# A change to a kernel

A Trainium2 kernel in raw Bass. Each change is traced through the code before it is run; then its result is given, and at the end why.

## The inputs

From the reference program:

~~~python
kernel_name = 'mk_xattn_ffn_d1_seqx_r8_6cf414'
~~~

The reference program's inputs, by name, type and shape:

~~~text
x: float32 [2, 512, 128]
ctx_1024: float32 [2, 77, 128]
L0_xattn_Wq: float32 [128, 128]
L0_xattn_bq: float32 [128]
L0_xattn_Wk: float32 [128, 128]
L0_xattn_bk: float32 [128]
L0_xattn_Wv: float32 [128, 128]
L0_xattn_bv: float32 [128]
L0_ffn_gate_w: float32 [128, 8]
L0_ffn_gate_b: float32 [8]
L0_ffn_w1: float32 [8, 128, 512]
L0_ffn_b1: float32 [8, 512]
L0_ffn_w2: float32 [8, 512, 128]
L0_ffn_b2: float32 [8, 128]
~~~

## The kernel

This version passes the check below. Parts that the changes do not touch are left out, as marked.

~~~python
from contextlib import ExitStack
import concourse.bass as bass
from concourse import mybir
F32 = mybir.dt.float32
BF16 = mybir.dt.bfloat16
F16 = mybir.dt.float16
U32 = mybir.dt.uint32
I32 = mybir.dt.int32
ALU = mybir.AluOpType
ACT = mybir.ActivationFunctionType
AX_X = mybir.AxisListType.X
P = 128
EPS = 1e-5
LOG_TINY = -87.33654
BIG = 4096.0
def xattn_moe_kernel(nc, x, ctx_in, Wq, bq, Wk, bk, Wv, bv, gate_w, gate_b, w1, b1, w2, b2, out):
    B, SQ, D = x.shape
    SKV = ctx_in.shape[1]
    E, _, H = w1.shape
    N = B * SQ
    I = SQ // P
    T = B * I
    S = E - 1
    J = S + T
    C = H // P
    SCALE = 1.0 / float(D) ** 0.5
    EXT = D + E
    ROW = EXT + 2
    RING = 8
    LOG_I, LOG_T, LOG_SQ = (n.bit_length() - 1 for n in (I, T, SQ))
    assert D == P and H == C * P and SKV <= P and B == 2 and E == 8 and T == S + 1
    assert (I, T, SQ) == (1 << LOG_I, 1 << LOG_T, 1 << LOG_SQ)
    rows_dram = nc.dram_tensor("token_rows", [N, ROW], F32).ap()
    with ExitStack() as ctx:
        def sb(name, shape, dt=F32):
            return ctx.enter_context(nc.sbuf_tensor(name, shape, dt))
        def sem(name):
            return ctx.enter_context(nc.semaphore(name))
        bank = [ctx.enter_context(nc.psum_tensor(f"bank{i}", [P, 512], F32)) for i in range(8)]
        x_sb = sb("x_sb", [P, B, I, EXT])
        ctx_sb = sb("ctx_sb", [SKV, B, D])
        wq_sb, wk_sb, wv_sb = sb("wq_sb", [P, D]), sb("wk_sb", [P, D]), sb("wv_sb", [P, D])
        bq_sb, bk_sb, bv_sb = sb("bq_sb", [P, 1]), sb("bk_sb", [P, 1]), sb("bv_sb", [1, D])
        bv_col = sb("bv_col", [P, 1])
        gw_sb, gb_sb = sb("gw_sb", [P, E]), sb("gb_sb", [P, E])
# ... lines 46 to 49 left out
        ident = sb("ident", [P, P])
        centre = sb("centre", [P, P])
        before = sb("before", [P, P], BF16)
# ... lines 53 to 66 left out
        score_w = sb("score_w", [P, B, SKV + E])
        bq_share = sb("bq_share", [P, 1])
        vT, v_sb = sb("vT", [P, B, SKV]), sb("v_sb", [SKV, B, EXT])
        stats, mv, varp, rstd = sb("stats", [P, T, 6]), sb("mv", [P, T, 2]), sb("varp", [P, T]), sb("rstd", [P, T])
        std = sb("std", [P, T])
        shift, mean_n = sb("shift", [P, T]), sb("mean_n", [P, T])
        xn, xT = sb("xn", [P, B, I, D]), sb("xT", [P, B, I, P])
        p_sb, pn_sb = sb("p_sb", [P, B, I, SKV]), sb("pn_sb", [P, B, I, SKV])
        smax, nsmax, ssum, sinv = (sb(n, [P, B, I]) for n in ("smax", "nsmax", "ssum", "sinv"))
        pT = sb("pT", [SKV, B, I, P])
        rows = sb("rows", [P, B, I, ROW])
        stats2, mv2, varp2, rstd2 = (sb("stats2", [P, T, 6]), sb("mv2", [P, T, 2]), sb("varp2", [P, T]),
# ... lines 79 to 111 left out
        x_loaded = [sem(f"x_loaded{b}") for b in range(B)]
        ctx_loaded, wq_loaded, wk_loaded, wv_loaded = (sem(n) for n in (
            "ctx_loaded", "wq_loaded", "wk_loaded", "wv_loaded"))
        bk_loaded, gate_loaded, experts_loaded, b1_loaded = (sem(n) for n in (
            "bk_loaded", "gate_loaded", "experts_loaded", "b1_loaded"))
        bq_share_ready = sem("bq_share_ready")
        bq_loaded, gw_loaded, bv_col_loaded = sem("bq_loaded"), sem("gw_loaded"), sem("bv_col_loaded")
        b2_loaded = sem("b2_loaded")
        expert0_loaded = sem("expert0_loaded")
        pool_chain, dve_chain = sem("pool_chain"), sem("dve_chain")
        ident_ready, consts_ready, centre_ready, ones_bf_ready, ones_row_ready, warm_ready = (sem(n) for n in (
            "ident_ready", "consts_ready", "centre_ready", "ones_bf_ready", "ones_row_ready", "warm_ready"))
        ctxT_ps, wqT_ps, kT_ps, sw_ps, vT_ps, v_ps, gwc_ps = (sem(n) for n in (
            "ctxT_ps", "wqT_ps", "kT_ps", "sw_ps", "vT_ps", "v_ps", "gwc_ps"))
        ctxT_ready, wqT_ready, kT_ready, gwc_ready, score_w_ready, vT_ready, v_ready = (sem(n) for n in (
            "ctxT_ready", "wqT_ready", "kT_ready", "gwc_ready", "score_w_ready", "vT_ready", "v_ready"))
        var_ready, rstd_ready, shift_ready = sem("var_ready"), sem("rstd_ready"), sem("shift_ready")
        act_xn_ready, dve_xn_ready, xT_ps, xT_ready = sem("act_xn_ready"), sem("dve_xn_ready"), sem("xT_ps"), sem("xT_ready")
        s_ps, max_ready, p_ready, pT_ps, pT_ready = (sem(n) for n in (
            "s_ps", "max_ready", "p_ready", "pT_ps", "pT_ready"))
        pn_ready, x1_ps, stats_ready = sem("pn_ready"), sem("x1_ps"), sem("stats_ready")
        xg_ready, x1_ready, zd_ready, ez_ready = (sem(n) for n in ("xg_ready", "x1_ready", "zd_ready", "ez_ready"))
# ... lines 134 to 150 left out
        x_dram = x.rearrange("b (p i) d -> b p i d", i=I)
        rows_store = rows_dram.rearrange("(p t) c -> p t c", t=T)
        out_dram = out.rearrange("b s d -> (b s) d")
        s_bank = [bank[0], bank[1]]
        pT_bank, xT_bank = [[bank[2], bank[0]], [bank[3], bank[1]]], [[bank[6], bank[7]], [bank[4], bank[5]]]
        def s_tile(b, i, n=SKV + E):
            return s_bank[b][:, i * (SKV + E):i * (SKV + E) + n]
        def x1_tile(b, i):
            return bank[4 + 2 * b + i // 2][:, (i % 2) * EXT:(i % 2 + 1) * EXT]
        def expert_of(engine, j):
            return None if j < S else engine.value_load(table[0:1, j - S:j - S + 1], min_val=0, max_val=E - 1)
        def w1_of(j, c):
            return (w1_sb[:, j + 1] if j < S else w1_more[:, j - S])[:, c * P:(c + 1) * P]
        def w2_of(j, e, c):
            return w2_sb[:, j + 1, c, :] if j < S else w2_sb[:, bass.ds(e, 1), c, :].rearrange("p a d -> p (a d)")
        def b1_of(j, e, c):
            return b1T[:, j + 1, c:c + 1] if j < S else b1T[:, bass.ds(e, 1), c:c + 1].rearrange("p a c -> p (a c)")
        def b2_of(j, e):
            return b2_wide[:, j + 1, :] if j < S else b2_wide[:, bass.ds(e, 1), :].rearrange("p a d -> p (a d)")
        xsT_bank = [bank[6], bank[0]]
        act_h_bank, dve_h_bank = [bank[4], bank[2]], [bank[5], bank[3]]
        y_bank = [bank[7], bank[1]]
        HALF = C // 2
        ACT_XN = 1
        POOL_HOT, ACT_HOT = 3, 2
        GATHER_ORDER = [1, 2, 3, 0] + list(range(4, RING))
        ACT_FIRST, DVE_FIRST, FIRST_ORDER = (3, 4, 1, 2), (0, 5, 6, 7), (3, 0, 4, 1, 5, 2, 6, 7)
        WARM_START, WARM_CTX, WARM_ROUTER, WARM_RANK, WARM_FIRST = 28, 9, 80, 44, 3
        block = ctx.enter_context(nc.Block())
        @block.sync
        def _(sp):
            sp.dma_start(x_sb[:, 0, :, 0:D], x_dram[0]).then_inc(x_loaded[0], 16)
            sp.dma_start(x_sb[:, 1, :, 0:D], x_dram[1]).then_inc(x_loaded[1], 16)
            sp.dma_start(bk_sb[:, :], bk.rearrange("(d a) -> d a", a=1)).then_inc(bk_loaded, 16)
            sp.dma_start(bq_sb[:, :], bq.rearrange("(d a) -> d a", a=1)).then_inc(bq_loaded, 16)
            sp.dma_start(gw_sb[:, :], gate_w).then_inc(gw_loaded, 16)
            sp.dma_start(bv_col[:, :], bv.rearrange("(d a) -> d a", a=1)).then_inc(bv_col_loaded, 16)
            sp.dma_start(bv_sb[:, :], bv.rearrange("(a d) -> a d", a=1)).then_inc(wv_loaded, 16)
            sp.dma_start(gb_sb[:, :], gate_b.rearrange("(a e) -> a e", a=1).to_broadcast([P, E])).then_inc(gate_loaded, 16)
            sp.dma_start(b1_sb[:, :], b1.rearrange("e (c q) -> (e c) q", q=P)).then_inc(b1_loaded, 16)
            for lo_e, hi_e in ((1, E // 2), (E // 2, E)):
                sp.dma_start(w1_sb[:, lo_e:hi_e], w1[lo_e:hi_e].rearrange("e d h -> d e h")).then_inc(experts_loaded, 16)
                for e in range(lo_e, hi_e):
                    sp.dma_start(w2_sb[:, e], w2[e].rearrange("(c p) d -> p c d", p=P)).then_inc(experts_loaded, 16)
            sp.dma_start(b2_wide[:, :, :], b2.rearrange("e d -> (e d)").rearrange("(a f) -> a f", a=1)
                         .to_broadcast([P, E * D])).then_inc(b2_loaded, 16)
            for b in range(B):
                sp.wait_ge(x1_ready, 2 * (b + 1))
                sp.dma_start(rows_store[:, b * I:(b + 1) * I, 0:EXT], rows[:, b, :, 0:EXT]).then_inc(rows_stored, 16)
            sp.wait_ge(means_ready, B)
            sp.wait_ge(rows_ready, 1)
            sp.dma_start(rows_store[:, :, EXT:], rows[:, :, :, EXT:].rearrange("p b i c -> p (b i) c")).then_inc(rows_stored, 16)
            sp.dma_start(w1_sb[:, 0], w1[0]).then_inc(expert0_loaded, 16)
            sp.dma_start(w2_sb[:, 0], w2[0].rearrange("(c p) d -> p c d", p=P)).then_inc(expert0_loaded, 16)
            sp.wait_ge(table_ready, 1)
            tiles = sp.value_load(table[0:1, T:T + 1], min_val=T, max_val=J)
            def copy_w1(k):
                e = sp.value_load(table[0:1, k:k + 1], min_val=0, max_val=E - 1)
                sp.dma_start(w1_more[:, k, :], w1_sb[:, bass.ds(e, 1), :].rearrange("p a h -> p (a h)")).then_inc(
                    w1_copied[k], 16)
            sp.wait_ge(experts_loaded, 16 * (2 + S))
            sp.wait_ge(expert0_loaded, 32)
            sp.wait_ge(gathered[1], 16)
            copy_w1(0)
            with ExitStack() as more:
                for j in range(T, J):
                    more.enter_context(sp.If(tiles > j))
                    copy_w1(j - S)
            sp.wait_ge(y_stored, 16 * T)
            with ExitStack() as more:
                for j in range(T, J):
                    more.enter_context(sp.If(tiles > j))
                    sp.wait_ge(late_stored[j - T], 16)
        @block.gpsimd
        def _(pool):
            made = [0]
            def step(ins):
                made[0] += 1
                ins.then_inc(pool_chain, 1)
            step(pool.memset(ident[:, :], 0.0))
            pool.memset(ones_bf[:, :], 1.0).then_inc(ones_bf_ready, 1)
# ... lines 232 to 244 left out
            def inverse_root(src, dst, b, at):
                pool.wait_ge(var_ready, at)
                t = slice(b * I, (b + 1) * I)
                pool.tensor_tensor(dst[:, t], src[:, t], half[:, :], ALU.pow).then_inc(rstd_ready, 1)
            for b in range(B):
                inverse_root(varp, rstd, b, b + 1)
# ... lines 251 to 268 left out
            pool.tensor_tensor(rows[:, :, :, EXT + 1], weighted[:, :].rearrange("p (b i) -> p b i", b=B),
                               inv_esum[:, :].rearrange("p (b i) -> p b i", b=B), ALU.mult).then_inc(rows_ready, 1)
            pool.wait_ge(lo_ready, 1)
            for t in range(T - POOL_HOT, T):
                ins = pool.tensor_scalar(lo_hot[:, t, :], lo_iota[:, :], lo[:, t:t + 1], None, ALU.is_equal)
            ins.then_inc(pool_hot_ready, 1)
            def gather(j):
                pool.indirect_dma_start(gat[:, j, :], None, rows_dram,
                                        bass.IndirectOffsetOnAxis(src_row[:, j:j + 1], 0)).then_inc(gathered[j % RING], 16)
            def scatter(j):
                pool.wait_ge(y_ready, j + 1)
                pool.indirect_dma_start(out_dram, bass.IndirectOffsetOnAxis(dst_row[:, j:j + 1], 0), y_sb[:, j, :], None,
                                        bounds_check=N - 1, oob_is_err=False).then_inc(
                                            y_stored if j < T else late_stored[j - T], 16)
            pool.wait_ge(rows_stored, 16 * (B + 1))
# ... lines 284 to 289 left out
            def gather_ahead(j):
                pool.wait_ge(gathered[j % RING], 16 * (j // RING))
                gather(j)
# ... lines 293 to 305 left out
        def _(act):
            act.wait_ge(warm_ready, 1)
            act.activation(warm[:, :], warm[:, :], ACT.Exp)
            act.dma_start(ctx_sb[:, :, :], ctx_in.rearrange("b s d -> s b d")).then_inc(ctx_loaded, 16)
            act.dma_start(wk_sb[:, :], Wk).then_inc(wk_loaded, 16)
            act.dma_start(wq_sb[:, :], Wq).then_inc(wq_loaded, 16)
            act.dma_start(wv_sb[:, :], Wv).then_inc(wv_loaded, 16)
            act.wait_ge(ctxT_ps, 1)
            act.copy(ctxT[:, :, :], bank[0][:, 0:B * SKV].rearrange("p (b s) -> p b s", b=B)).then_inc(ctxT_ready, 1)
            act.wait_ge(bq_loaded, 16)
            act.mul(bq_share[:, :], bq_sb[:, :], 1.0 / D).then_inc(bq_share_ready, 1)
            act.wait_ge(kT_ps, 1)
            act.wait_ge(bk_loaded, 16)
            act.activation(kT[:, :, :], bank[2][:, 0:B * SKV].rearrange("p (b s) -> p b s", b=B), ACT.Identity,
                           bias=bk_sb[:, 0:1]).then_inc(kT_ready, 1)
            act.wait_ge(bq_share_ready, 1)
            act.wait_ge(wqT_ps, 1)
            act.activation(wqT[:, :], bank[1][:, 0:P], ACT.Identity, bias=bq_share[:, 0:1]).then_inc(wqT_ready, 1)
            def evict_pairs(b, to, banks, rows_n, done, ready):
                for h in range(I // 2):
                    act.wait_ge(done, 2 * b + h + 1)
                    act.copy(to[:, b, 2 * h:2 * h + 2], banks[b][h][0:rows_n, 0:2 * P]
                             .rearrange("p (i q) -> p i q", i=2)).then_inc(ready, 1)
            def normalize(b):
                act.wait_ge(x_loaded[b], 16)
                act.wait_ge(shift_ready, b + 1)
                for i in range(ACT_XN):
                    t = b * I + i
                    act.activation(xn[:, b, i], x_sb[:, b, i, 0:D], ACT.Identity, bias=shift[:, t:t + 1],
                                   scale=rstd[:, t:t + 1]).then_inc(act_xn_ready, 1)
            normalize(0)
            act.wait_ge(sw_ps, 1)
            act.copy(score_w[:, :, 0:SKV], bank[3][:, 0:B * SKV].rearrange("p (b s) -> p b s", b=B)).then_inc(
                score_w_ready, 1)
            evict_pairs(0, xT, xT_bank, P, xT_ps, xT_ready)
            normalize(1)
            act.wait_ge(vT_ps, 1)
            act.wait_ge(bv_col_loaded, 16)
            act.activation(vT[:, :, :], bank[2][:, 0:B * SKV].rearrange("p (b s) -> p b s", b=B), ACT.Identity,
                           bias=bv_col[:, 0:1]).then_inc(vT_ready, 1)
            evict_pairs(1, xT, xT_bank, P, xT_ps, xT_ready)
            def exp_scores(b):
                act.wait_ge(max_ready, b + 1)
                for i in range(I):
                    act.activation(p_sb[:, b, i], s_tile(b, i, SKV), ACT.Exp, bias=nsmax[:, b, i:i + 1], scale=SCALE,
                                   accum_out=ssum[:, b, i:i + 1]).then_inc(p_ready, 1)
            exp_scores(0)
            exp_scores(1)
            evict_pairs(0, pT, pT_bank, SKV, pT_ps, pT_ready)
            evict_pairs(1, pT, pT_bank, SKV, pT_ps, pT_ready)
            for k in range(2 * B):
                act.wait_ge(stats_ready, k + 1)
                act.copy(rows[:, k // 2, k % 2 * 2:k % 2 * 2 + 2, 0:EXT],
                         bank[4 + k][:, 0:2 * EXT].rearrange("p (i d) -> p i d", i=2)).then_inc(x1_ready, 1)
            act.wait_ge(neg_mean_ready, 1)
            for t in range(T):
                act.wait_ge(x1_ready, t // 2 + 1)
                act.activation(centred[:, t, :], rows[:, t // I, t % I, 0:D], ACT.Identity,
                               bias=neg_mean[:, t:t + 1]).then_inc(centred_ready, 1)
            act.wait_ge(zd_ready, 1)
            act.activation(ez[:, :, :], zd[:, :, :], ACT.Exp).then_inc(ez_ready, 1)
            act.wait_ge(consts_ready, 1)
            act.wait_ge(lo_f_ready, 1)
            mine = range(T - POOL_HOT - ACT_HOT, T - POOL_HOT)
            for t in mine:
                act.activation(away[:, t, :], lo_iota[:, :], ACT.Abs, bias=lo_f[:, t:t + 1], scale=-1.0).then_inc(away_ready, 1)
            for k, t in enumerate(mine):
                act.wait_ge(away_ready, k + 1)
                act.activation(lo_hot[:, t, :], away[:, t, :], ACT.Relu, bias=1.0, scale=-1.0).then_inc(act_hot_ready, 1)
            def copy_xsT(j):
                act.wait_ge(xsT_ps, j + 1)
                act.copy(xsT[:, j % 2], xsT_bank[j % 2][:, 0:P]).then_inc(xsT_ready, 1)
            def relu_half(j):
                e = expert_of(act, j)
                act.wait_ge(act_h_ps, j + 1)
                for c in range(HALF):
                    act.activation(hT[:, j % 2, c], act_h_bank[j % 2][:, c * P:(c + 1) * P], ACT.Relu,
                                   bias=b1_of(j, e, c)).then_inc(act_h_ready, 1)
            act.wait_ge(own_scale_ready, 1)
            act.wait_ge(act_hot_ready, ACT_HOT)
            for t in ACT_FIRST:
                if t not in mine:
                    act.wait_ge(hot_ready, 1)
                act.mul(first_hot[:, t, :], lo_hot[:, t, :], own_scale[:, t:t + 1]).then_inc(act_first_ready, 1)
            act.wait_ge(table_ready, 1)
            tiles = act.value_load(table[0:1, T:T + 1], min_val=T, max_val=J)
# ... lines 392 to 411 left out
        def _(dve):
            made = [0]
            def step(ins):
                made[0] += 1
                ins.then_inc(dve_chain, 1)
                return made[0]
            def settled(at=None):
                dve.wait_ge(dve_chain, made[0] if at is None else at)
            def over_e(a, n=E):
                return a.unsqueeze(2).to_broadcast([a.shape[0], a.shape[1], n])
            def over_t(a, n=T):
                return a.unsqueeze(1).to_broadcast([a.shape[0], n, a.shape[1]])
            def variance(src, b, stats, mv, varp):
                for i in range(I):
                    last = step(dve.bn_stats(stats[:, b * I + i, :], src(i)))
                for i in range(I):
                    settled(last - I + 1 + i)
                    step(dve.bn_aggr(mv[:, b * I + i, :], stats[:, b * I + i, :]))
                settled()
                t = slice(b * I, (b + 1) * I)
                dve.tensor_scalar(varp[:, t], mv[:, t, 1], EPS, None, ALU.add).then_inc(var_ready, 1)
            def row_shift(b):
                ts = slice(b * I, (b + 1) * I)
                dve.wait_ge(rstd_ready, b + 1)
                step(dve.tensor_tensor(mean_n[:, ts], mv[:, ts, 0], rstd[:, ts], ALU.mult))
                settled()
                dve.tensor_scalar(shift[:, ts], mean_n[:, ts], -1.0, 1.0, ALU.mult, ALU.add).then_inc(shift_ready, 1)
            def normalize(t):
                dve.tensor_scalar(xn[:, t // I, t % I], x_sb[:, t // I, t % I, 0:D], rstd[:, t:t + 1], shift[:, t:t + 1],
                                  ALU.mult, ALU.add).then_inc(dve_xn_ready, 1)
            dve.memset(warm[:, :], 0.0).then_inc(warm_ready, 1)
            for b in range(B):
                dve.wait_ge(x_loaded[b], 16)
                variance(lambda i: x_sb[:, b, i, 0:D], b, stats, mv, varp)
            row_shift(0)
            dve.wait_ge(shift_ready, 1)
            for t in range(ACT_XN, I):
                normalize(t)
            dve.wait_ge(gwc_ps, 1)
            dve.tensor_copy(score_w[:, :, SKV:], over_t(bank[4][:, 0:E], B)).then_inc(gwc_ready, 1)
            row_shift(1)
            std_at = step(dve.tensor_tensor(std[:, :], varp[:, :], rstd[:, :], ALU.mult))
            dve.wait_ge(shift_ready, 2)
            for t in range(I + ACT_XN, T):
                normalize(t)
            def row_max(b):
                dve.wait_ge(s_ps, b + 1)
                step(dve.tensor_reduce(smax[:, b], s_bank[b][:, 0:I * (SKV + E)].rearrange(
                    "p (i s) -> p i s", i=I)[:, :, 0:SKV], AX_X, ALU.max))
                settled(std_at)
                dve.tensor_tensor(x_sb[:, b, :, D:], s_bank[b][:, 0:I * (SKV + E)].rearrange(
                    "p (i s) -> p i s", i=I)[:, :, SKV:], over_e(std[:, b * I:(b + 1) * I]), ALU.mult).then_inc(xg_ready, 1)
                settled()
                dve.tensor_scalar(nsmax[:, b], smax[:, b], -SCALE, None, ALU.mult).then_inc(max_ready, 1)
            def softmax(b):
                dve.wait_ge(p_ready, I * (b + 1))
                step(dve.reciprocal(sinv[:, b], ssum[:, b]))
                settled()
                dve.tensor_tensor(pn_sb[:, b], p_sb[:, b], over_e(sinv[:, b], SKV), ALU.mult).then_inc(pn_ready, 1)
            row_max(0)
            row_max(1)
            softmax(0)
            dve.wait_ge(v_ps, 1)
            dve.tensor_copy(v_sb[:, :, :], bank[3][0:SKV, 0:B * EXT].rearrange("p (b d) -> p b d", b=B))
            dve.tensor_copy(b1T[:, :, :], bank[3][:, B * EXT:B * EXT + E * C].rearrange("p (e c) -> p e c", c=C)).then_inc(v_ready, 1)
            softmax(1)
            def first_stats(k):
                t = 2 * k
                dve.wait_ge(x1_ps, k + 1)
                dve.bn_stats(stats2[:, t, :], x1_tile(t // I, t % I)[:, 0:D])
            def second_stats(k):
                t = 2 * k + 1
                dve.bn_stats(stats2[:, t, :], x1_tile(t // I, t % I)[:, 0:D]).then_inc(stats_ready, 1)
            def pair_mean(k):
                dve.wait_ge(stats_ready, k + 1)
                for t in (2 * k, 2 * k + 1):
                    at = step(dve.bn_aggr(mv2[:, t, :], stats2[:, t, :]))
                return at
            def batch_variance(b, means_at):
                settled(means_at)
                ts = slice(b * I, (b + 1) * I)
                dve.tensor_scalar(varp2[:, ts], mv2[:, ts, 1], EPS, None, ALU.add).then_inc(var_ready, 1)
            for k in range(2):
                first_stats(k)
# ... lines 496 to 506 left out
            def normalized_logits(b):
                dve.wait_ge(x1_ready, 2 * (b + 1))
                dve.wait_ge(rstd_ready, B + b + 1)
                ts = slice(b * I, (b + 1) * I)
                return step(dve.tensor_tensor(zr[:, ts, :], rows[:, b, :, D:EXT], over_e(rstd2[:, ts], E), ALU.mult))
            def logits(b, zr_at):
                ts = slice(b * I, (b + 1) * I)
                settled(zr_at)
                return step(dve.tensor_tensor(z[:, ts, :], zr[:, ts, :], over_t(gb_sb[:, :], I), ALU.add))
            def best_of(b, z_at):
                settled(z_at)
                return [step(dve.max(top[:, t, :], z[:, t, :])) for t in range(b * I, (b + 1) * I)]
            def indices(t, top_ready_at):
                settled(top_ready_at)
                return step(dve.max_index(top_at[:, t, :], top[:, t, :], z[:, t, :]))
            def keep_means(b):
                dve.tensor_copy(rows[:, b, :, EXT], mv2[:, b * I:(b + 1) * I, 0]).then_inc(means_ready, 1)
            zr_at = normalized_logits(0)
            dve.tensor_scalar(neg_mean[:, :], mv2[:, :, 0], -1.0, None, ALU.mult).then_inc(neg_mean_ready, 1)
            z_at = logits(0, zr_at)
            keep_means(0)
# ... lines 528 to 538 left out
            step(dve.tensor_tensor(gap[:, :], top[:, :, 1], top[:, :, 0], ALU.subtract))
            dve.tensor_tensor(zd[:, :, :], top[:, :, :], over_e(top[:, :, 0], 8), ALU.subtract).then_inc(zd_ready, 1)
            settled()
            step(dve.scalar_tensor_tensor(out=second[:, :], in0=gap[:, :], scalar=LOG_TINY, in1=top_at[:, :, 1],
                                          op0=ALU.is_gt, op1=ALU.mult))
            settled()
            dve.tensor_tensor(pick[:, :], second[:, :], top_at[:, :, 0], ALU.max).then_inc(pick_ready, 1)
            dve.wait_ge(pick_ready, 1)
            dve.tensor_tensor(chosen[:, 0:T, :], over_t(e_iota[:, :]), over_e(pick[:, :]),
# ... lines 548 to 598 left out
            def scale_one_hot(t):
                dve.tensor_scalar(first_hot[:, t, :], lo_hot[:, t, :], own_scale[:, t:t + 1], None, ALU.mult).then_inc(
                    dve_first_ready, 1)
# ... lines 602 to 623 left out
            settled()
            dve.tensor_tensor(dst_row[:, :], part_pb[:, :], part_ie[:, :], ALU.add).then_inc(dst_ready, 1)
            def scale_rows(j):
                dve.wait_ge(gathered[j % RING], 16 * (j // RING + 1))
                dve.tensor_scalar(xs[:, j % 2], gat[:, j, 0:D], gat[:, j, EXT:EXT + 1], gat[:, j, EXT + 1:EXT + 2], ALU.subtract,
                                  ALU.mult).then_inc(xs_ready, 1)
            def relu_half(j):
                e = expert_of(dve, j)
                dve.wait_ge(dve_h_ps, j + 1)
                for c in range(HALF, C):
                    dve.tensor_scalar(hT[:, j % 2, c], dve_h_bank[j % 2][:, (c - HALF) * P:(c - HALF + 1) * P],
                                      b1_of(j, e, c), 0.0, ALU.add, ALU.max).then_inc(dve_h_ready, 1)
            def add_b2(j):
                e = expert_of(dve, j)
                if j >= 2:
                    dve.wait_ge(y_ready, j - 1)
                if j == 0:
                    dve.wait_ge(gathered[0], 16)
                dve.tensor_tensor(xb2[:, j % 2], gat[:, j, 0:D], b2_of(j, e), ALU.add).then_inc(xb2_ready, 1)
            def add_residual(j):
                dve.wait_ge(xb2_ready, j + 1)
                dve.wait_ge(y_ps, j + 1)
                dve.tensor_tensor(y_sb[:, j, :], y_bank[j % 2][:, 0:D], xb2[:, j % 2], ALU.add).then_inc(y_ready, 1)
            def step_and_next(j):
                if j == 0:
# ... lines 649 to 676 left out
            def finish(j):
                add_b2(j - 1)
                add_residual(j - 2)
                relu_half(j)
                add_b2(j)
                add_residual(j - 1)
                add_residual(j)
# ... lines 684 to 689 left out
        def _(pe):
            def keep_warm(n, to):
                for _ in range(n):
                    pe.matmul(to[:, 0:P], ones_bf[:, :], ones_bf[:, :], start=True, stop=True)
            pe.wait_ge(ones_bf_ready, 1)
            keep_warm(WARM_START, bank[7])
            pe.wait_ge(ident_ready, 1)
            pe.wait_ge(ctx_loaded, 16)
            for b in range(B):
                ins = pe.transpose(bank[0][:, b * SKV:(b + 1) * SKV], ctx_sb[:, b, :], ident[0:SKV, 0:SKV])
            ins.then_inc(ctxT_ps, 1)
            keep_warm(WARM_CTX, bank[7])
            pe.wait_ge(wk_loaded, 16)
            pe.wait_ge(ctxT_ready, 1)
            ctxT_all = ctxT[:, :, :].rearrange("p b s -> p (b s)")
            pe.matmul(bank[2][:, 0:B * SKV], wk_sb[:, :], ctxT_all, start=True, stop=True).then_inc(kT_ps, 1)
            pe.wait_ge(centre_ready, 1)
            pe.wait_ge(wq_loaded, 16)
            pe.matmul(bank[1][:, 0:P], wq_sb[:, :], centre[:, :], start=True, stop=True).then_inc(wqT_ps, 1)
            pe.wait_ge(gw_loaded, 16)
            pe.matmul(bank[4][:, 0:E], centre[:, :], gw_sb[:, :], start=True, stop=True).then_inc(gwc_ps, 1)
            def transpose_x(b):
                for i in range(I):
                    if i < ACT_XN:
                        pe.wait_ge(act_xn_ready, b * ACT_XN + i + 1)
                    else:
                        pe.wait_ge(dve_xn_ready, b * (I - ACT_XN) + i - ACT_XN + 1)
                    ins = pe.transpose(xT_bank[b][i // 2][:, i % 2 * P:(i % 2 + 1) * P], xn[:, b, i], ident[:, :])
                    if i % 2 == 1:
                        ins.then_inc(xT_ps, 1)
            pe.wait_ge(kT_ready, 1)
            pe.wait_ge(wqT_ready, 1)
            pe.matmul(bank[3][:, 0:B * SKV], wqT[:, :], kT[:, :, :].rearrange("p b s -> p (b s)"),
                      start=True, stop=True).then_inc(sw_ps, 1)
            transpose_x(0)
            def score_pair(b, h):
                pe.wait_ge(xT_ready, 2 * b + h + 1)
                for i in (2 * h, 2 * h + 1):
                    ins = pe.matmul(s_tile(b, i), xT[:, b, i], score_w[:, b], start=True, stop=True)
                if h == I // 2 - 1:
                    ins.then_inc(s_ps, 1)
            pe.wait_ge(wv_loaded, 32)
            pe.matmul(bank[2][:, 0:B * SKV], wv_sb[:, :], ctxT_all, start=True, stop=True).then_inc(vT_ps, 1)
            v_bank = bank[3]
            def values(b):
                o = v_bank[0:SKV, b * EXT:b * EXT + D]
                pe.matmul(o, ctxT[:, b, :], wv_sb[:, :], start=True, stop=False)
                pe.matmul(o, ones_row[:, 0:SKV], bv_sb[:, :], start=False, stop=True)
            pe.wait_ge(ones_row_ready, 1)
            pe.wait_ge(gwc_ready, 1)
            pe.wait_ge(score_w_ready, 1)
            values(0)
            score_pair(0, 0)
            transpose_x(1)
            score_pair(0, 1)
            score_pair(1, 0)
            score_pair(1, 1)
            values(1)
            pe.wait_ge(vT_ready, 1)
            for b in range(B):
                pe.matmul(v_bank[0:SKV, b * EXT + D:(b + 1) * EXT], vT[:, b, :], score_w[:, b, SKV:],
                          start=True, stop=True)
            pe.wait_ge(b1_loaded, 16)
            pe.transpose(v_bank[:, B * EXT:B * EXT + E * C], b1_sb[:, :], ident[0:E * C, 0:E * C]).then_inc(v_ps, 1)
            def transpose_p(b):
                pe.wait_ge(pn_ready, b + 1)
                for i in range(I):
                    ins = pe.transpose(pT_bank[b][i // 2][0:SKV, i % 2 * P:(i % 2 + 1) * P], pn_sb[:, b, i], ident[:, :])
                    if i % 2 == 1:
                        ins.then_inc(pT_ps, 1)
            def add_x(b):
                pe.wait_ge(xg_ready, b + 1)
                for i in range(I):
                    pe.matmul(x1_tile(b, i), ident[:, :], x_sb[:, b, i, :], start=i % 2 == 0, stop=False,
                              skip_group_check=True)
            def attend_pair(b, h):
                pe.wait_ge(pT_ready, 2 * b + h + 1)
                for i in (2 * h, 2 * h + 1):
                    ins = pe.matmul(x1_tile(b, i), pT[:, b, i], v_sb[:, b], start=False, stop=True, skip_group_check=True)
                ins.then_inc(x1_ps, 1)
            add_x(0)
            transpose_p(0)
            add_x(1)
            pe.wait_ge(v_ready, 1)
            attend_pair(0, 0)
            transpose_p(1)
# ... lines 776 to 788 left out
            pe.matmul(rank, before[:, :], chosen[:, :, :].rearrange("p t e -> p (t e)"), start=False, stop=True,
                      skip_group_check=True).then_inc(rank_ps, 1)
            keep_warm(WARM_RANK, bank[0])
            pe.wait_ge(hot_ready, 1)
            pe.wait_ge(pool_hot_ready, 1)
            pe.wait_ge(act_hot_ready, ACT_HOT)
            for t in range(T):
                ins = pe.matmul(bank[3][:, 0:2 * J], lo_hot[:, t, :], hit[:, t].rearrange("p a j -> p (a j)"),
                                start=t == 0, stop=t == T - 1)
            ins.then_inc(slot_ps, 1)
            pe.wait_ge(centred_ready, T)
            for k, t in enumerate(FIRST_ORDER):
# ... lines 801 to 804 left out
                ins = pe.matmul(xsT_bank[0][:, 0:P], centred[:, t, :], first_hot[:, t, :], start=k == 0, stop=k == T - 1)
            ins.then_inc(xsT_ps, 1)
            def turn_x(j):
                pe.wait_ge(xs_ready, j)
                pe.transpose(xsT_bank[j % 2][:, 0:P], xs[:, j % 2], ident[:, :]).then_inc(xsT_ps, 1)
            def layer1(j):
                if j >= S:
                    pe.wait_ge(w1_copied[j - S], 16)
                pe.wait_ge(xsT_ready, j + 1)
                for c in range(C):
                    to, at, done = ((act_h_bank, c, act_h_ps) if c < HALF else (dve_h_bank, c - HALF, dve_h_ps))
                    ins = pe.matmul(to[j % 2][:, at * P:(at + 1) * P], w1_of(j, c), xsT[:, j % 2], start=True, stop=True)
                    if c in (HALF - 1, C - 1):
                        ins.then_inc(done, 1)
            def layer2(j):
                e = expert_of(pe, j)
# ... lines 821 to 824 left out
                for c in range(C):
# ... lines 826 to 830 left out
                    if j == 0 and c == HALF - 1:
                        turn_x(1)
                ins.then_inc(y_ps, 1)
            def step_and_next(j):
                if j == 0:
# ... lines 836 to 863 left out
_INS = ['x', 'ctx_1024', 'L0_xattn_Wq', 'L0_xattn_bq', 'L0_xattn_Wk', 'L0_xattn_bk', 'L0_xattn_Wv', 'L0_xattn_bv',
        'L0_ffn_gate_w', 'L0_ffn_gate_b', 'L0_ffn_w1', 'L0_ffn_b1', 'L0_ffn_w2', 'L0_ffn_b2']
def kernel(**inputs):
# ... lines 867 to 872 left out
    for name in _INS:
        a = _np.ascontiguousarray(inputs[name])
        arrays[f"in_{name}"] = a
        args.append(nc.dram_tensor(f"in_{name}", a.shape, _mybir.dt.from_np(a.dtype), kind="ExternalInput").ap())
    shape = inputs['x'].shape
    args.append(nc.dram_tensor("out_0", shape, _mybir.dt.float32, kind="ExternalOutput").ap())
# ... lines 879 to 882 left out
~~~

## The check

Each version is built for the chip and then run in the instruction-level simulator with its race detector on. The run must end, and the outputs must be finite and agree with the reference within bounds. A version can fail by a data race, a semaphore race, a deadlock, NaN or inf, wrong values, a read of memory that it has not written, or a refusal by the build. The simulator fills memory that was never written with NaN and refuses most reads of bytes that still belong to an earlier tile. The race detector takes semaphore waits and drains, with what follows from them, as order. Queue order serves between TensorE's matmuls and transposes, except in the row-tile case below; on another engine it does not order a compute instruction's write after an earlier compute instruction's read, whatever the distance. It also counts as data races, when nothing orders them, two engines on one PSUM bank and 32-partition quadrant, reads included; two matmuls from different row tiles of one tiling mode into one bank and quadrant; and two Pool instructions in which different Q7 cores both read or both write the same 16 partitions, the cores being counted from each operand's start partition. A wait on an engine's compute instruction covers its earlier compute instructions. Most reads of SBUF or PSUM bytes last written under another tensor's name are refused, padding included.

## Change 1, to the kernel above

~~~diff
--- before.py
+++ after.py
@@ -37,7 +37,7 @@
         def sem(name):
             return ctx.enter_context(nc.semaphore(name))
         bank = [ctx.enter_context(nc.psum_tensor(f"bank{i}", [P, 512], F32)) for i in range(8)]
-        x_sb = sb("x_sb", [P, B, I, EXT])
+        x_sb, xg = sb("x_sb", [P, B, I, D]), sb("xg", [P, B, I, E])
         ctx_sb = sb("ctx_sb", [SKV, B, D])
         wq_sb, wk_sb, wv_sb = sb("wq_sb", [P, D]), sb("wk_sb", [P, D]), sb("wv_sb", [P, D])
         bq_sb, bk_sb, bv_sb = sb("bq_sb", [P, 1]), sb("bk_sb", [P, 1]), sb("bv_sb", [1, D])
@@ -69,10 +69,9 @@
         vT, v_sb = sb("vT", [P, B, SKV]), sb("v_sb", [SKV, B, EXT])
         stats, mv, varp, rstd = sb("stats", [P, T, 6]), sb("mv", [P, T, 2]), sb("varp", [P, T]), sb("rstd", [P, T])
         std = sb("std", [P, T])
-        shift, mean_n = sb("shift", [P, T]), sb("mean_n", [P, T])
         xn, xT = sb("xn", [P, B, I, D]), sb("xT", [P, B, I, P])
         p_sb, pn_sb = sb("p_sb", [P, B, I, SKV]), sb("pn_sb", [P, B, I, SKV])
-        smax, nsmax, ssum, sinv = (sb(n, [P, B, I]) for n in ("smax", "nsmax", "ssum", "sinv"))
+        nsmax, ssum, sinv = (sb(n, [P, B, I]) for n in ("nsmax", "ssum", "sinv"))
         pT = sb("pT", [SKV, B, I, P])
         rows = sb("rows", [P, B, I, ROW])
         stats2, mv2, varp2, rstd2 = (sb("stats2", [P, T, 6]), sb("mv2", [P, T, 2]), sb("varp2", [P, T]),
@@ -125,8 +124,8 @@
             "ctxT_ps", "wqT_ps", "kT_ps", "sw_ps", "vT_ps", "v_ps", "gwc_ps"))
         ctxT_ready, wqT_ready, kT_ready, gwc_ready, score_w_ready, vT_ready, v_ready = (sem(n) for n in (
             "ctxT_ready", "wqT_ready", "kT_ready", "gwc_ready", "score_w_ready", "vT_ready", "v_ready"))
-        var_ready, rstd_ready, shift_ready = sem("var_ready"), sem("rstd_ready"), sem("shift_ready")
-        act_xn_ready, dve_xn_ready, xT_ps, xT_ready = sem("act_xn_ready"), sem("dve_xn_ready"), sem("xT_ps"), sem("xT_ready")
+        var_ready, rstd_ready = sem("var_ready"), sem("rstd_ready")
+        xn_ready, xT_ps, xT_ready = sem("xn_ready"), sem("xT_ps"), sem("xT_ready")
         s_ps, max_ready, p_ready, pT_ps, pT_ready = (sem(n) for n in (
             "s_ps", "max_ready", "p_ready", "pT_ps", "pT_ready"))
         pn_ready, x1_ps, stats_ready = sem("pn_ready"), sem("x1_ps"), sem("stats_ready")
@@ -151,8 +150,8 @@
         x_dram = x.rearrange("b (p i) d -> b p i d", i=I)
         rows_store = rows_dram.rearrange("(p t) c -> p t c", t=T)
         out_dram = out.rearrange("b s d -> (b s) d")
-        s_bank = [bank[0], bank[1]]
-        pT_bank, xT_bank = [[bank[2], bank[0]], [bank[3], bank[1]]], [[bank[6], bank[7]], [bank[4], bank[5]]]
+        s_bank = [bank[0], bank[2]]
+        pT_bank, xT_bank = [[bank[1], bank[0]], [bank[3], bank[2]]], [[bank[1], bank[2]], [bank[3], bank[1]]]
         def s_tile(b, i, n=SKV + E):
             return s_bank[b][:, i * (SKV + E):i * (SKV + E) + n]
         def x1_tile(b, i):
@@ -171,17 +170,15 @@
         act_h_bank, dve_h_bank = [bank[4], bank[2]], [bank[5], bank[3]]
         y_bank = [bank[7], bank[1]]
         HALF = C // 2
-        ACT_XN = 1
         POOL_HOT, ACT_HOT = 3, 2
         GATHER_ORDER = [1, 2, 3, 0] + list(range(4, RING))
         ACT_FIRST, DVE_FIRST, FIRST_ORDER = (3, 4, 1, 2), (0, 5, 6, 7), (3, 0, 4, 1, 5, 2, 6, 7)
-        WARM_START, WARM_CTX, WARM_ROUTER, WARM_RANK, WARM_FIRST = 28, 9, 80, 44, 3
+        WARM_START, WARM_ROUTER, WARM_RANK, WARM_FIRST = 28, 80, 44, 3
         block = ctx.enter_context(nc.Block())
         @block.sync
         def _(sp):
-            sp.dma_start(x_sb[:, 0, :, 0:D], x_dram[0]).then_inc(x_loaded[0], 16)
-            sp.dma_start(x_sb[:, 1, :, 0:D], x_dram[1]).then_inc(x_loaded[1], 16)
-            sp.dma_start(bk_sb[:, :], bk.rearrange("(d a) -> d a", a=1)).then_inc(bk_loaded, 16)
+            sp.dma_start(x_sb[:, 0], x_dram[0]).then_inc(x_loaded[0], 16)
+            sp.dma_start(x_sb[:, 1], x_dram[1]).then_inc(x_loaded[1], 16)
             sp.dma_start(bq_sb[:, :], bq.rearrange("(d a) -> d a", a=1)).then_inc(bq_loaded, 16)
             sp.dma_start(gw_sb[:, :], gate_w).then_inc(gw_loaded, 16)
             sp.dma_start(bv_col[:, :], bv.rearrange("(d a) -> d a", a=1)).then_inc(bv_col_loaded, 16)
@@ -309,50 +306,44 @@
             act.dma_start(ctx_sb[:, :, :], ctx_in.rearrange("b s d -> s b d")).then_inc(ctx_loaded, 16)
             act.dma_start(wk_sb[:, :], Wk).then_inc(wk_loaded, 16)
             act.dma_start(wq_sb[:, :], Wq).then_inc(wq_loaded, 16)
+            act.dma_start(bk_sb[:, :], bk.rearrange("(d a) -> d a", a=1)).then_inc(bk_loaded, 16)
             act.dma_start(wv_sb[:, :], Wv).then_inc(wv_loaded, 16)
             act.wait_ge(ctxT_ps, 1)
             act.copy(ctxT[:, :, :], bank[0][:, 0:B * SKV].rearrange("p (b s) -> p b s", b=B)).then_inc(ctxT_ready, 1)
-            act.wait_ge(bq_loaded, 16)
-            act.mul(bq_share[:, :], bq_sb[:, :], 1.0 / D).then_inc(bq_share_ready, 1)
             act.wait_ge(kT_ps, 1)
             act.wait_ge(bk_loaded, 16)
             act.activation(kT[:, :, :], bank[2][:, 0:B * SKV].rearrange("p (b s) -> p b s", b=B), ACT.Identity,
                            bias=bk_sb[:, 0:1]).then_inc(kT_ready, 1)
+            act.wait_ge(bq_loaded, 16)
+            act.mul(bq_share[:, :], bq_sb[:, :], 1.0 / D).then_inc(bq_share_ready, 1)
             act.wait_ge(bq_share_ready, 1)
             act.wait_ge(wqT_ps, 1)
             act.activation(wqT[:, :], bank[1][:, 0:P], ACT.Identity, bias=bq_share[:, 0:1]).then_inc(wqT_ready, 1)
-            def evict_pairs(b, to, banks, rows_n, done, ready):
-                for h in range(I // 2):
-                    act.wait_ge(done, 2 * b + h + 1)
-                    act.copy(to[:, b, 2 * h:2 * h + 2], banks[b][h][0:rows_n, 0:2 * P]
-                             .rearrange("p (i q) -> p i q", i=2)).then_inc(ready, 1)
-            def normalize(b):
-                act.wait_ge(x_loaded[b], 16)
-                act.wait_ge(shift_ready, b + 1)
-                for i in range(ACT_XN):
-                    t = b * I + i
-                    act.activation(xn[:, b, i], x_sb[:, b, i, 0:D], ACT.Identity, bias=shift[:, t:t + 1],
-                                   scale=rstd[:, t:t + 1]).then_inc(act_xn_ready, 1)
-            normalize(0)
-            act.wait_ge(sw_ps, 1)
-            act.copy(score_w[:, :, 0:SKV], bank[3][:, 0:B * SKV].rearrange("p (b s) -> p b s", b=B)).then_inc(
-                score_w_ready, 1)
-            evict_pairs(0, xT, xT_bank, P, xT_ps, xT_ready)
-            normalize(1)
             act.wait_ge(vT_ps, 1)
             act.wait_ge(bv_col_loaded, 16)
             act.activation(vT[:, :, :], bank[2][:, 0:B * SKV].rearrange("p (b s) -> p b s", b=B), ACT.Identity,
                            bias=bv_col[:, 0:1]).then_inc(vT_ready, 1)
-            evict_pairs(1, xT, xT_bank, P, xT_ps, xT_ready)
+            act.wait_ge(sw_ps, 1)
+            act.mul(score_w[:, :, 0:SKV], bank[3][:, 0:B * SKV].rearrange("p (b s) -> p b s", b=B), SCALE).then_inc(
+                score_w_ready, 1)
+            for b in range(B):
+                for h in range(I // 2):
+                    act.wait_ge(xT_ps, 2 * b + h + 1)
+                    act.activation(xT[:, b, 2 * h:2 * h + 2], xT_bank[b][h][:, 0:2 * P].rearrange("p (i q) -> p i q", i=2),
+                                   ACT.Identity, bias=1.0).then_inc(xT_ready, 1)
             def exp_scores(b):
                 act.wait_ge(max_ready, b + 1)
+                act.wait_ge(xg_ready, b + 1)
                 for i in range(I):
-                    act.activation(p_sb[:, b, i], s_tile(b, i, SKV), ACT.Exp, bias=nsmax[:, b, i:i + 1], scale=SCALE,
+                    act.activation(p_sb[:, b, i], s_tile(b, i, SKV), ACT.Exp, bias=nsmax[:, b, i:i + 1],
                                    accum_out=ssum[:, b, i:i + 1]).then_inc(p_ready, 1)
             exp_scores(0)
             exp_scores(1)
-            evict_pairs(0, pT, pT_bank, SKV, pT_ps, pT_ready)
-            evict_pairs(1, pT, pT_bank, SKV, pT_ps, pT_ready)
+            for b in range(B):
+                for h in range(I // 2):
+                    act.wait_ge(pT_ps, 2 * b + h + 1)
+                    act.copy(pT[:, b, 2 * h:2 * h + 2], pT_bank[b][h][0:SKV, 0:2 * P]
+                             .rearrange("p (i q) -> p i q", i=2)).then_inc(pT_ready, 1)
             for k in range(2 * B):
                 act.wait_ge(stats_ready, k + 1)
                 act.copy(rows[:, k // 2, k % 2 * 2:k % 2 * 2 + 2, 0:EXT],
@@ -430,39 +421,31 @@
                 settled()
                 t = slice(b * I, (b + 1) * I)
                 dve.tensor_scalar(varp[:, t], mv[:, t, 1], EPS, None, ALU.add).then_inc(var_ready, 1)
-            def row_shift(b):
-                ts = slice(b * I, (b + 1) * I)
-                dve.wait_ge(rstd_ready, b + 1)
-                step(dve.tensor_tensor(mean_n[:, ts], mv[:, ts, 0], rstd[:, ts], ALU.mult))
-                settled()
-                dve.tensor_scalar(shift[:, ts], mean_n[:, ts], -1.0, 1.0, ALU.mult, ALU.add).then_inc(shift_ready, 1)
             def normalize(t):
-                dve.tensor_scalar(xn[:, t // I, t % I], x_sb[:, t // I, t % I, 0:D], rstd[:, t:t + 1], shift[:, t:t + 1],
-                                  ALU.mult, ALU.add).then_inc(dve_xn_ready, 1)
+                dve.tensor_scalar(xn[:, t // I, t % I], x_sb[:, t // I, t % I], mv[:, t, 0:1], rstd[:, t:t + 1],
+                                  ALU.subtract, ALU.mult).then_inc(xn_ready, 1)
             dve.memset(warm[:, :], 0.0).then_inc(warm_ready, 1)
             for b in range(B):
                 dve.wait_ge(x_loaded[b], 16)
-                variance(lambda i: x_sb[:, b, i, 0:D], b, stats, mv, varp)
-            row_shift(0)
-            dve.wait_ge(shift_ready, 1)
-            for t in range(ACT_XN, I):
+                variance(lambda i: x_sb[:, b, i], b, stats, mv, varp)
+            dve.wait_ge(rstd_ready, 1)
+            for t in range(I // 2):
                 normalize(t)
             dve.wait_ge(gwc_ps, 1)
-            dve.tensor_copy(score_w[:, :, SKV:], over_t(bank[4][:, 0:E], B)).then_inc(gwc_ready, 1)
-            row_shift(1)
+            dve.tensor_copy(score_w[:, :, SKV:], over_t(bank[0][:, 0:E], B)).then_inc(gwc_ready, 1)
+            for t in range(I // 2, I):
+                normalize(t)
+            dve.wait_ge(rstd_ready, 2)
+            for t in range(I, T):
+                normalize(t)
             std_at = step(dve.tensor_tensor(std[:, :], varp[:, :], rstd[:, :], ALU.mult))
-            dve.wait_ge(shift_ready, 2)
-            for t in range(I + ACT_XN, T):
-                normalize(t)
             def row_max(b):
                 dve.wait_ge(s_ps, b + 1)
-                step(dve.tensor_reduce(smax[:, b], s_bank[b][:, 0:I * (SKV + E)].rearrange(
-                    "p (i s) -> p i s", i=I)[:, :, 0:SKV], AX_X, ALU.max))
+                dve.tensor_reduce(nsmax[:, b], s_bank[b][:, 0:I * (SKV + E)].rearrange(
+                    "p (i s) -> p i s", i=I)[:, :, 0:SKV], AX_X, ALU.max, negate=True).then_inc(max_ready, 1)
                 settled(std_at)
-                dve.tensor_tensor(x_sb[:, b, :, D:], s_bank[b][:, 0:I * (SKV + E)].rearrange(
+                dve.tensor_tensor(xg[:, b], s_bank[b][:, 0:I * (SKV + E)].rearrange(
                     "p (i s) -> p i s", i=I)[:, :, SKV:], over_e(std[:, b * I:(b + 1) * I]), ALU.mult).then_inc(xg_ready, 1)
-                settled()
-                dve.tensor_scalar(nsmax[:, b], smax[:, b], -SCALE, None, ALU.mult).then_inc(max_ready, 1)
             def softmax(b):
                 dve.wait_ge(p_ready, I * (b + 1))
                 step(dve.reciprocal(sinv[:, b], ssum[:, b]))
@@ -692,13 +675,17 @@
                 for _ in range(n):
                     pe.matmul(to[:, 0:P], ones_bf[:, :], ones_bf[:, :], start=True, stop=True)
             pe.wait_ge(ones_bf_ready, 1)
-            keep_warm(WARM_START, bank[7])
+            keep_warm(WARM_START, bank[3])
             pe.wait_ge(ident_ready, 1)
             pe.wait_ge(ctx_loaded, 16)
             for b in range(B):
                 ins = pe.transpose(bank[0][:, b * SKV:(b + 1) * SKV], ctx_sb[:, b, :], ident[0:SKV, 0:SKV])
             ins.then_inc(ctxT_ps, 1)
-            keep_warm(WARM_CTX, bank[7])
+            def add_x(b, i):
+                pe.matmul(x1_tile(b, i)[:, 0:D], ident[:, :], x_sb[:, b, i], start=i % 2 == 0, stop=False,
+                          skip_group_check=True)
+            pe.wait_ge(x_loaded[0], 16)
+            add_x(0, 0)
             pe.wait_ge(wk_loaded, 16)
             pe.wait_ge(ctxT_ready, 1)
             ctxT_all = ctxT[:, :, :].rearrange("p b s -> p (b s)")
@@ -706,70 +693,76 @@
             pe.wait_ge(centre_ready, 1)
             pe.wait_ge(wq_loaded, 16)
             pe.matmul(bank[1][:, 0:P], wq_sb[:, :], centre[:, :], start=True, stop=True).then_inc(wqT_ps, 1)
+            add_x(0, 1)
+            add_x(0, 2)
             pe.wait_ge(gw_loaded, 16)
-            pe.matmul(bank[4][:, 0:E], centre[:, :], gw_sb[:, :], start=True, stop=True).then_inc(gwc_ps, 1)
-            def transpose_x(b):
-                for i in range(I):
-                    if i < ACT_XN:
-                        pe.wait_ge(act_xn_ready, b * ACT_XN + i + 1)
-                    else:
-                        pe.wait_ge(dve_xn_ready, b * (I - ACT_XN) + i - ACT_XN + 1)
-                    ins = pe.transpose(xT_bank[b][i // 2][:, i % 2 * P:(i % 2 + 1) * P], xn[:, b, i], ident[:, :])
-                    if i % 2 == 1:
-                        ins.then_inc(xT_ps, 1)
+            pe.matmul(bank[0][:, 0:E], centre[:, :], gw_sb[:, :], start=True, stop=True).then_inc(gwc_ps, 1)
+            pe.wait_ge(wv_loaded, 32)
             pe.wait_ge(kT_ready, 1)
+            pe.matmul(bank[2][:, 0:B * SKV], wv_sb[:, :], ctxT_all, start=True, stop=True).then_inc(vT_ps, 1)
             pe.wait_ge(wqT_ready, 1)
             pe.matmul(bank[3][:, 0:B * SKV], wqT[:, :], kT[:, :, :].rearrange("p b s -> p (b s)"),
                       start=True, stop=True).then_inc(sw_ps, 1)
-            transpose_x(0)
+            add_x(0, 3)
+            def transpose_pair(b, h):
+                for i in (2 * h, 2 * h + 1):
+                    pe.wait_ge(xn_ready, b * I + i + 1)
+                    ins = pe.transpose(xT_bank[b][h][:, i % 2 * P:(i % 2 + 1) * P], xn[:, b, i], ident[:, :])
+                ins.then_inc(xT_ps, 1)
             def score_pair(b, h):
                 pe.wait_ge(xT_ready, 2 * b + h + 1)
                 for i in (2 * h, 2 * h + 1):
                     ins = pe.matmul(s_tile(b, i), xT[:, b, i], score_w[:, b], start=True, stop=True)
                 if h == I // 2 - 1:
                     ins.then_inc(s_ps, 1)
-            pe.wait_ge(wv_loaded, 32)
-            pe.matmul(bank[2][:, 0:B * SKV], wv_sb[:, :], ctxT_all, start=True, stop=True).then_inc(vT_ps, 1)
+            transpose_pair(0, 0)
+            pe.wait_ge(x_loaded[1], 16)
+            add_x(1, 0)
+            pe.wait_ge(vT_ready, 1)
+            transpose_pair(0, 1)
+            pe.wait_ge(gwc_ready, 1)
+            pe.wait_ge(score_w_ready, 1)
+            score_pair(0, 0)
+            score_pair(0, 1)
+            transpose_pair(1, 0)
+            transpose_pair(1, 1)
+            add_x(1, 1)
+            score_pair(1, 0)
+            score_pair(1, 1)
             v_bank = bank[3]
             def values(b):
                 o = v_bank[0:SKV, b * EXT:b * EXT + D]
                 pe.matmul(o, ctxT[:, b, :], wv_sb[:, :], start=True, stop=False)
                 pe.matmul(o, ones_row[:, 0:SKV], bv_sb[:, :], start=False, stop=True)
             pe.wait_ge(ones_row_ready, 1)
-            pe.wait_ge(gwc_ready, 1)
-            pe.wait_ge(score_w_ready, 1)
             values(0)
-            score_pair(0, 0)
-            transpose_x(1)
-            score_pair(0, 1)
-            score_pair(1, 0)
-            score_pair(1, 1)
             values(1)
-            pe.wait_ge(vT_ready, 1)
             for b in range(B):
                 pe.matmul(v_bank[0:SKV, b * EXT + D:(b + 1) * EXT], vT[:, b, :], score_w[:, b, SKV:],
                           start=True, stop=True)
             pe.wait_ge(b1_loaded, 16)
             pe.transpose(v_bank[:, B * EXT:B * EXT + E * C], b1_sb[:, :], ident[0:E * C, 0:E * C]).then_inc(v_ps, 1)
+            add_x(1, 2)
+            add_x(1, 3)
+            def add_gates(b):
+                pe.wait_ge(xg_ready, b + 1)
+                for h in range(I // 2):
+                    pe.matmul(bank[4 + 2 * b + h][:, 0:2 * EXT].rearrange("p (i d) -> p i d", i=2)[:, :, D:], ident[:, :],
+                              xg[:, b, 2 * h:2 * h + 2], start=False, stop=False, skip_group_check=True)
+            add_gates(0)
+            add_gates(1)
             def transpose_p(b):
                 pe.wait_ge(pn_ready, b + 1)
                 for i in range(I):
                     ins = pe.transpose(pT_bank[b][i // 2][0:SKV, i % 2 * P:(i % 2 + 1) * P], pn_sb[:, b, i], ident[:, :])
                     if i % 2 == 1:
                         ins.then_inc(pT_ps, 1)
-            def add_x(b):
-                pe.wait_ge(xg_ready, b + 1)
-                for i in range(I):
-                    pe.matmul(x1_tile(b, i), ident[:, :], x_sb[:, b, i, :], start=i % 2 == 0, stop=False,
-                              skip_group_check=True)
             def attend_pair(b, h):
                 pe.wait_ge(pT_ready, 2 * b + h + 1)
                 for i in (2 * h, 2 * h + 1):
                     ins = pe.matmul(x1_tile(b, i), pT[:, b, i], v_sb[:, b], start=False, stop=True, skip_group_check=True)
                 ins.then_inc(x1_ps, 1)
-            add_x(0)
             transpose_p(0)
-            add_x(1)
             pe.wait_ge(v_ready, 1)
             attend_pair(0, 0)
             transpose_p(1)
~~~

### Trace

1. The hunks in order.
- `x_sb` shrinks to `[P, B, I, D]`; new `xg` is `[P, B, I, E]`.
- `shift`, `mean_n` and `smax` go.
- Semaphores: `shift_ready`, `act_xn_ready` and `dve_xn_ready` go; `xn_ready` is new.
- Banks: `s_bank` becomes 0, 2; `pT_bank` [[1,0],[3,2]]; `xT_bank` [[1,2],[3,1]].
- `ACT_XN` and `WARM_CTX` go; `bk` moves from the SP queue to the ACT queue.
- ACT: the order changes, `score_w` is scaled by SCALE, xT eviction adds 1.0, exp waits on `xg_ready`.
- DVE: it normalizes all eight tiles, reads gwc from bank 0, and writes `nsmax` with `negate=True`.
- PE: warm-up on bank 3, `add_x` split and moved early, new order, new `add_gates`.

2. Arithmetic. E=8 gives S=7, T=8, I=4, and EXT=136. The old xn was x·rstd + (1 − mean·rstd). The new DVE line computes (x − mean)·rstd, and `ACT.Identity, bias=1.0` adds the 1 on the way to `xT`, so `xT` holds the same quantity. SCALE now sits in `score_w[:, :, 0:SKV]`, so the score columns arrive scaled. `nsmax` is −max of them and exp has no scale: SCALE·s − max(SCALE·s), as before. The gate columns `SKV:` are written by DVE without SCALE, and `xg` is still gate times std. The values agree.

3. New operands. `mv[:, t, 0:1]` and `rstd[:, t:t+1]` are both fp32 [P,1], which the shared scalar dtype needs. The reduce reads one PSUM tensor; the `xg` product reads one PSUM and one SBUF tensor. `bias=1.0` already stands in the Relu line of the kernel. The `add_gates` output is `[P, 2, 8]` with steps 136 and 1, inside 272 columns of one bank, and its moving operand `xg[:, b, 2h:2h+2]` is `[P, 2, 8]`. The shapes match.

4. DVE same-engine reads. Is `mv` settled before `normalize`? Each `variance` ends with `settled()` after the `bn_aggr` steps, so both batches are settled before the first normalize. `rstd` tiles 0..3 follow `rstd_ready` 1, and tiles 4..7 follow 2. `std` reads `varp`: Pool waits `var_ready` 2 before the increment that makes `rstd_ready` 2, so that write is covered. `row_max` waits `settled(std_at)`, where `std_at` comes from `step`, so dropping the earlier chain steps shifts both sides of the count together.

5. PE, first part. Transposes write bank 0; ACT copies them and signals `ctxT_ready`. kT goes to bank 2 after that wait, wqT to bank 1. The gwc matmul into bank 0 is after `ctxT_ready`, so ACT has left the bank. vT into bank 2 follows `kT_ready`. The sw matmul into bank 3 follows `wqT_ready`; the bank-3 warm-ups before it are PE's own writes. Every reuse here has its wait.

6. Could the new xT banks collide with an eviction still running?
- Pair (0,0) on bank 1: `wqT_ready` was waited.
- Pair (0,1) on bank 2: `pe.wait_ge(vT_ready, 1)` is directly before it.
- Pair (1,0) on bank 3: `score_w_ready` was waited before the scores.
- Pair (1,1) on bank 1: `score_pair(0, 0)` waited `xT_ready` 1.
The `xn_ready` thresholds run 1, 2, 3, 4, then 5..8, matching DVE's order t=0..7. No collision.

7. Scores. Batch 0 writes bank 0 after `gwc_ready`, when DVE has copied gwc out. Batch 1 writes bank 2 after `xT_ready` 3, which covers the (0,1) eviction of bank 2. On the reading side, DVE makes the reduce and the `xg` product, and ACT's exp waits both `max_ready` and `xg_ready`. The second wait matters: `max_ready` now fires while DVE still has to read the bank for `xg`. With `act.wait_ge(xg_ready, b + 1)` the two engines are never in it together. While exp(0) reads bank 0, `row_max(1)` reads bank 2.

8. Bank 3 afterwards: `values(0)` follows `xT_ready` 4, so the (1,0) eviction is over. Each values pair closes before the next `start=True`, so clearing the bits loses no open sum. Gate columns of v need `vT_ready` and `gwc_ready`, both waited. DVE reads the bank after `v_ps`, and PE writes it next in `transpose_p(1)`, after `v_ready`.

9. The x1 accumulation in banks 4 to 7. `add_x(0, 0)` has `start=True` on bank 4 columns 0:128; the Trainium skill's PSUM page says this clears the bits of the whole bank on the written quadrants. `add_x(0, 1)` then writes 136:264 with clear bits, so it overwrites. Do columns 128:136 and 264:272 hold anything with a set bit? No printed matmul touches them in between: gwc and xT have left banks 4 to 7, and the warm-up has left bank 7. So `add_gates` with `start=False` overwrites and sets the bits there. The same holds for bank 5 (tiles 2, 3), bank 6 (`add_x(1,0)`, `(1,1)`) and bank 7 (`(1,2)`, `(1,3)`). `attend_pair` then finds set bits on all 136 columns and adds.

10. Who writes the data first? `x_sb` is read by PE after `x_loaded[0]` and `x_loaded[1]`; `xg` is read after `xg_ready` b+1; `ident` after `ident_ready`. `x_sb` no longer has gate columns, and DVE's reads of it use the new shape. `bk_loaded` still gets its 16, from ACT. `wv_loaded` still gets 16 from each of two queues and is only waited at 32.

11. pT banks. `transpose_p(0)` writes banks 1 and 0. Bank 1 was last evicted under `xT_ready` 4, waited in `score_pair(1, 1)`. Bank 0 was last read by exp(0) and `xg`; `pn_ready` 1 follows `p_ready` 4 and the earlier DVE instructions. `transpose_p(1)` writes bank 3 (after `v_ready`) and bank 2 (after `pn_ready` 2, hence `p_ready` 8). Closed.

12. Deadlock walk. ACT: ctxT, kT, wqT, vT, sw, then xT; PE produces them in that order, with wqT before vT and needing no later ACT result. DVE: tiles 0, 1, then `gwc_ps`, which PE issues without any xn. PE's `vT_ready` wait needs only the vT matmul already issued. `add_gates(1)` needs `s_ps` 2, issued earlier. `pn_ready` 1 needs exp(0), which needs only `max_ready` and `xg_ready`. No cycle appears.

13. The lines after `transpose_p(1)` on PE (776 to 788) are left out, so the router warm-up bank cannot be read; the change does not touch them. By the time `pT_ready` 4 has been waited, all four evictions are done in either bank plan.

14. Weighing: the riskiest new access is `add_gates` onto columns that depend on bits cleared much earlier by `add_x`; the lack of any other matmul in banks 4 to 7, with `start=i % 2 == 0`, closes it. The next is exp beside the `xg` read, closed by the added `xg_ready` wait. No fault was found; the forecast is a pass, with the residue in the unprinted router lines and the `negate` argument.

Verdict before the run: it passes the check (chance of passing: 88 in 100).

### Result

The version passed the check. It also gave the right result on a Trainium2 chip.

## Why change 1 passed

A near version failed with a data race:

~~~text
PsumBankConflict: PSUM bank conflict (core 0): Activation READ(bank0) and the earlier DVE READ(bank0) both use PSUM bank 0, partitions 0-31, and nothing orders them: the earlier instruction is DVE instruction #31 and engine Activation is only synchronized with DVE instructions through #30.
Prior Instruction I-1100 : DVE TensorTensor wait:S[dve_chain]>=17 out=[dt.float32@xg_set:[[64, 128], [1, 32]]] in=[dt.float32@bank0_set+77:[[512, 128], [85, 4], [1, 8]], dt.float32@std_set:[[8, 128], [1, 4], [0, 8]]] op=AluOpType.mult  update:S[xg_ready]++1
[cut]
~~~

From that version to this one:

~~~diff
--- before.py
+++ after.py
@@ -334,4 +334,5 @@
             def exp_scores(b):
                 act.wait_ge(max_ready, b + 1)
+                act.wait_ge(xg_ready, b + 1)
                 for i in range(I):
                     act.activation(p_sb[:, b, i], s_tile(b, i, SKV), ACT.Exp, bias=nsmax[:, b, i:i + 1],
~~~

The easiest place to break is bank 0 (bank 2 for batch 1) between `row_max(b)` and `exp_scores(b)`. Before the change, `max_ready` was incremented by the `nsmax` `tensor_scalar`. That came after the `xg` product in DVE order, so one wait covered both DVE reads of the bank.

The change moves that increment onto the `tensor_reduce` with `negate=True`, and the product reading columns `SKV:` comes after it. `max_ready` therefore no longer covers the product. `act.wait_ge(xg_ready, b + 1)` does.

The near version lacks exactly that line. Its message names the pair: an Activation read of bank 0 against DVE instruction #31, the `TensorTensor` into `xg_set` reading `bank0_set+77`, with Activation synchronized only through #30. By the code, #30 is most likely the reduce.

The deciding rule is that two engines may not be in one PSUM bank and quadrant unordered, reads included. The check states it. The Trainium skill's PSUM page agrees and measured ScalarE-read against VectorE-read raising the collision on trn2, whichever columns are touched. The near version on a chip: not run.

`add_gates` is also sound: `add_x` with `start=i % 2 == 0` clears the bank's bits, so the gate columns are overwritten, and `attend_pair` then adds.

The trace in hindsight. The forecast was right. Step 7 decided it: it saw that `max_ready` fires while DVE still has to read the bank, and named the `xg_ready` wait that the near version lacks.

Step 12 is false twice. "needs only the vT matmul already issued": the vT eviction also waits `bv_col_loaded` and stands behind the `bq_loaded` wait. "which needs only `max_ready` and `xg_ready`": on the ACT queue exp(0) also stands behind all four xT evictions, so behind `xT_ps` 4. Neither adds a cycle.

Step 13 rests on left-out lines, including the wait for `pT_ready` 4. The pass settles, for this run, the doubts about `negate` and the router lines.

To carry over. When a semaphore increment moves to an earlier instruction of an engine, list the later instructions it used to cover, and check that each one still reading or writing the same PSUM bank is covered, by a wait on it or on a later compute instruction of its engine, or by a drain with what follows from it, before another engine enters that bank.
